# A change to a kernel

A Trainium2 kernel in raw Bass. Each change is traced through the code before it is run; then its result is given, and at the end why.

## The inputs

From the reference program:

~~~python
kernel_name = 'mk_cond_resid_d4_seqx_r4_804f51'
~~~

The reference program's inputs, by name, type and shape:

~~~text
x: float32 [128, 64, 1024]
itok_B_0_15: int32 [128]
itok_B_78_3631: int32 [128]
itok_B_1_7: int32 [128]
itok_B_8_3872: int32 [128]
L0_cond_weights: float32 [16, 64, 64]
L1_cond_log_dt: float32 [64]
L1_cond_C: float32 [64, 64, 2]
L1_cond_log_A_real: float32 [64, 64]
L1_cond_A_imag: float32 [64, 64]
L1_cond_D: float32 [64]
L2_cond_weight: float32 [1024, 1024]
L2_cond_bias: float32 [1024]
L2_cond_lora_a_weights: float32 [8, 16, 1024]
L2_cond_lora_b_weights: float32 [8, 1024, 16]
L2_cond_scaling_factors: float32 [8]
L3_cond_log_dt: float32 [64]
L3_cond_C: float32 [64, 64, 2]
L3_cond_log_A_real: float32 [64, 64]
L3_cond_A_imag: float32 [64, 64]
L3_cond_D: float32 [64]
~~~

## The kernel

This version passes the check below. Parts that the changes do not touch are left out, as marked.

~~~python
import math
from contextlib import ExitStack
import concourse.bass as bass
from concourse import mybir
ALU = mybir.AluOpType
ACT = mybir.ActivationFunctionType
F32 = mybir.dt.float32
F16 = mybir.dt.float16
I32 = mybir.dt.int32
U8 = mybir.dt.uint8
P = 128
B, C, T = 128, 64, 1024
NBLK = T // P
NID, NADAPT, RANK = 16, 8, 16
NMODE = 64
XS, WS = 32.0, 64.0
FS = XS * WS
PAIRS = B // 2
NXIN = 4
GPAIRS = 8
STEPS = PAIRS // GPAIRS
NPART = 4
HG = 4
NG = C // HG
COLS = HG * B
TB = 32
CH = 2 * C // NBLK
KROW = P + T
ROUND = 12582912.0
# ... lines 30 to 35 left out
def at_least(engine, semaphore, value):
    if not (isinstance(value, int) and value <= 0):
        engine.wait_ge(semaphore, value)
def build(nc, x, ids0, len1, ids2, len3, w0, ssm1, ssm3, w2, bias2, lora_a, lora_b, lora_s, out):
    with ExitStack() as ctx:
        def sem(name):
            return ctx.enter_context(nc.semaphore(name))
        def sb(name, shape, dt):
            return ctx.enter_context(nc.sbuf_tensor(name, shape, dt))
        x1_dram = nc.dram_tensor("x1_scratch", [NBLK, P, C, B], F32).ap()
        krow_t = nc.dram_tensor("krow_scratch", [2, C, 2, KROW], F16)
        krow = krow_t.ap()
        ps = ctx.enter_context(nc.psum_tensor("ps", [P, 8, 512], F32))
# ... lines 49 to 52 left out
        adapter_scale = sb("adapter_scale", [P, B], F32)
        biasx = sb("biasx", [P, NBLK], F32)
        mask1 = sb("mask1", [P, NBLK, B], U8)
        past3 = sb("past3", [P, T], U8)
        flip = sb("flip", [P, P], F16)
        gbuf = sb("gbuf", [P, 40 * 256], F32)
# ... lines 59 to 82 stand in the diff
            return part_of(arena, at_kb, kb, dt)
        pick = area(0, 32, F16).rearrange("p (n s d) -> p n s d", n=PAIRS, s=2)
        xin = area(32, 16).rearrange("p (s n t) -> p s n t", s=NXIN, n=GPAIRS)
        xh = area(48, 4, F16).rearrange("p (s n t) -> p s n t", s=2, n=GPAIRS)
        xl = area(52, 4, F16).rearrange("p (s n t) -> p s n t", s=2, n=GPAIRS)
        xq = area(56, 64).rearrange("p (k d b) -> p k d b", k=2, d=C)
# ... lines 89 to 95 stand in the diff
        x2l = area(40, 8, F16).rearrange("p (h k b) -> p h k b", h=HG, k=NBLK)
        x3h = area(48, 8, F16).rearrange("p (h k b) -> p h k b", h=HG, k=NBLK)
        x3l = area(56, 8, F16).rearrange("p (h k b) -> p h k b", h=HG, k=NBLK)
        outt = area(64, 16).rearrange("p (h t) -> p h t", h=HG)
# ... lines 100 to 103 left out
        half_own = small[:, 10:12]
        half_oth = small[:, 12:14]
        act_gate = small[:, 48:49]
        pcol = small[:, 0:1]
        phase_own = small[:, 1:2]
        phase_oth = small[:, 2:3]
        quarter_own = small[:, 3:4]
        quarter_oth = small[:, 4:5]
        rank_scale = small[:, 5:6]
        rank_adapter = small[:, 6:7]
# ... lines 114 to 120 left out
        consts_loaded = sem("consts_loaded")
        iota_done = sem("iota_done")
        ids_loaded = sem("ids_loaded")
        w0_loaded = sem("w0_loaded")
        ssm_loaded = sem("ssm_loaded")
# ... lines 126 to 128 left out
        params_ready = sem("params_ready")
        params_turned = sem("params_turned")
        turned_copied = sem("turned_copied")
        angles_ready = sem("angles_ready")
        sines_ready = sem("sines_ready")
# ... lines 134 to 139 left out
        k_split = sem("k_split")
        krow_stored = sem("krow_stored")
        zeros_ready = sem("zeros_ready")
        w0_ready = sem("w0_ready")
        w0_hi = sem("w0_hi")
        w0_lo = sem("w0_lo")
        pick_cleared = sem("pick_cleared")
        pick_summed = sem("pick_summed")
        pick_hi_copied = sem("pick_hi_copied")
        pick_lo_copied = sem("pick_lo_copied")
        x_loaded = [sem(f"x_loaded{s}") for s in range(4)]
        x_hi = sem("x_hi")
        x_lo = sem("x_lo")
# ... lines 153 to 158 stand in the diff
        w2_ready = sem("w2_ready")
        w2_turned = sem("w2_turned")
        w2_hi = sem("w2_hi")
        w2_lo = sem("w2_lo")
        x1_loaded = [sem(f"x1_loaded{h}") for h in range(HG)]
# ... lines 164 to 168 left out
        g1_turned = sem("g1_turned")
# ... lines 170 to 185 left out
        LOT_B, LOT_A, LOT_W = 0, 1, 2
        x_pairs = x.rearrange("(n q) c t -> (q c) n t", q=2)
        def lot_target(n, part):
            if isinstance(n, int) and n == LOT_B:
                return bt[:, part, :].rearrange("p (m o) -> p m o", m=NBLK)
            if isinstance(n, int) and n == LOT_A:
                return at[:, part, :, :]
            return w2t[:, part, :, bass.ds((n - LOT_W) * P, P)]
# ... lines 194 to 208 stand in the diff
                at_least(sp, x_hi, n - 3)
# ... lines 210 to 233 stand in the diff
                sp.dma_start(tile, src).then_inc((g1_loaded, g3_loaded)[v][h], 16)
            def load_x1(g, h):
                src = x1_dram.rearrange("k p d b -> p d k b")[:, bass.ds(HG * g + h, 1)].rearrange("p o k b -> p (o k) b")
                sp.dma_start(x1f[:, h], src).then_inc(x1_loaded[h], 16)
# ... lines 238 to 258 stand in the diff
                sp.wait_ge(x2_lo, HG * (g - 1) + h + 1)
                load_x1(g, h)
            for h in range(HG):
                reload_first(1, h)
# ... lines 263 to 280 left out
        def _(pool):
            nc.gpsimd.iota(pcoli, [[0, 1]], base=0, channel_multiplier=1).then_inc(iota_done, 1)
            nc.gpsimd.iota(tcoli, [[P, NBLK]], base=P - 1, channel_multiplier=-1).then_inc(iota_done, 1)
            nc.gpsimd.iota(trowi[:, 0:T], [[1, T]], base=0, channel_multiplier=0).then_inc(iota_done, 1)
            nc.gpsimd.memset(ident[:, :], 0.0).then_inc(iota_done, 1)
            nc.gpsimd.memset(flip[:, :], 0.0).then_inc(iota_done, 1)
            pool.wait_ge(iota_done, 5)
            nc.gpsimd.affine_select(out=ident[:, :], in_=ident[:, :], compare_op=ALU.not_equal, fill=1.0, base=0,
                                    pattern=[[-1, P]], channel_multiplier=1).then_inc(iota_done, 1)
            nc.gpsimd.affine_select(out=flip[:, :], in_=flip[:, :], compare_op=ALU.not_equal, fill=1.0 / XS, base=-(P - 1),
# ... lines 291 to 302 stand in the diff
                    for q in range(2):
                        mm = nc.tensor.matmul(ps[q * C:(q + 1) * C, n % 8, e * PAIRS:(e + 1) * PAIRS], src[:, 8 * dgroup + e, :],
                                              onehot[:, :].rearrange("i (n q) -> i q n", q=2)[:, q, :], start=True, stop=True)
                mm.then_inc(pick_summed, 1)
            pe.wait_ge(pick_hi_copied, 8)
            pe.wait_ge(pick_lo_copied, 8)
            def turn_params():
                pe.wait_ge(params_ready, 1)
                nc.tensor.transpose(ps[:, 5, 0:NBLK], bias_rev[0:NBLK, :], ident[0:NBLK, 0:NBLK])
                for n in range(4):
                    mm = nc.tensor.transpose(ps[:, 4, n * P:(n + 1) * P], prm[:, 1024 + n * P:1024 + (n + 1) * P], ident[:, :])
                mm.then_inc(params_turned, 1)
            def sum_k(c):
                pe.wait_ge(tables_ready, c + 1)
                if isinstance(c, int) and c == 0:
                    pe.wait_ge(turned_copied, 1)
                at_least(pe, k_scaled, c)
                for h in range(CH):
                    mm = nc.tensor.matmul(ps[0:TB, 4, h * TB:(h + 1) * TB], turn_own[:, h * TB:(h + 1) * TB],
                                          turn_r[:, h * TB:(h + 1) * TB], start=True, stop=True)
                mm.then_inc(k_summed, 1)
            def turn_lot(n):
                pe.wait_ge(w2_ready, n + 1)
                at_least(pe, w2_hi, n)
                at_least(pe, w2_lo, n)
                for m in range(NBLK):
                    mm = nc.tensor.transpose(ps[:, 6 + m // 4, (m % 4) * P:(m % 4 + 1) * P], wrow_rev[:, m * P:(m + 1) * P],
                                             ident[:, :])
                mm.then_inc(w2_turned, 1)
            def stage0(i, first):
                for m in range(2 * STEPS):
                    n = 2 * STEPS * i + m
                    s = m % 2
                    k, step = m // STEPS, m % STEPS
                    blk = 2 * i + k
                    pe.wait_ge(x_hi, n + 1)
                    pe.wait_ge(x_lo, n + 1)
                    at_least(pe, s0_left_out, n - 1)
                    at_least(pe, s0_right_out, n - 1)
                    for j in range(GPAIRS):
                        o = ps[:, 2 * s + j // 4, (j % 4) * P:(j % 4 + 1) * P]
                        w = pick[:, step * GPAIRS + j]
                        nc.tensor.matmul(o, xh[:, s, j, :], w[:, 0, :], start=True, stop=False)
                        nc.tensor.matmul(o, xh[:, s, j, :], w[:, 1, :], start=False, stop=False)
# ... lines 347 to 366 stand in the diff
            pe.wait_ge(s0_left_out, NBLK * STEPS)
            pe.wait_ge(s0_right_out, NBLK * STEPS)
            pe.wait_ge(k_scaled, NBLK)
            pe.wait_ge(w2_hi, LOT_W + NBLK)
            pe.wait_ge(w2_lo, LOT_W + NBLK)
            def conv1(g, h):
# ... lines 373 to 382 left out
                for d in range(NBLK):
                    for q, (part, xx) in enumerate(products):
                        w = g1[:, h, part, d * P:(d + 1) * P]
                        first, last = d == 0 and q == 0, q == 2
# ... lines 387 to 416 left out
            def conv3(g, h):
# ... lines 418 to 428 left out
                for j in range(NBLK):
                    for xx, parts in ((x3h, (0, 1)), (x3l, (0,))):
                        w = xx[:, h, j, :]
                        for part in parts:
                            first = j == 0 and xx is x3h and part == 0
# ... lines 434 to 462 left out
        def _(act):
            def load_lot(n):
                at_least(act, w2_ready, n)
                if isinstance(n, int) and n == LOT_B:
                    for a in range(NADAPT):
                        act.dma_start(wrow.rearrange("p (k a r) -> p k a r", k=NBLK, a=NADAPT)[:, :, a, :],
                                      lora_b[a].rearrange("(k o) r -> o k r", k=NBLK)).then_inc(wrow_loaded, 16)
                elif isinstance(n, int) and n == LOT_A:
                    act.dma_start(wrow, lora_a.rearrange("a r i -> (a r) i")).then_inc(wrow_loaded, 16)
                else:
                    act.dma_start(wrow, w2[bass.ds((n - LOT_W) * P, P), :]).then_inc(wrow_loaded, 16)
            def store_k(c):
                act.wait_ge(k_split, c + 1)
                rows = krow.rearrange("v h s n -> (v h) s n")[bass.ds(c * CH, CH)]
# ... lines 477 to 479 left out
            for v in range(2):
                rows = slice(v * C, (v + 1) * C)
                log_dt, cc, log_ar, a_imag, dd = ssm[v]
                act.dma_start(prm[rows, 0:1], log_dt.rearrange("(h o) -> h o", o=1)).then_inc(ssm_loaded, 16)
                act.dma_start(prm[rows, 64:128], log_ar).then_inc(ssm_loaded, 16)
                act.dma_start(prm[rows, 128:192], a_imag).then_inc(ssm_loaded, 16)
                act.dma_start(prm[rows, 192:320], cc.rearrange("h n r -> h (n r)")).then_inc(ssm_loaded, 16)
                act.dma_start(prm[0:1, 320 + v * C:320 + (v + 1) * C], dd.rearrange("(o h) -> o h", o=1)).then_inc(ssm_loaded, 16)
            load_lot(LOT_B)
            for a in range(NADAPT):
                act.dma_start(rank_scale[a * RANK:(a + 1) * RANK, :],
                              lora_s[a:a + 1].rearrange("(o a) -> o a", o=1).to_broadcast([RANK, 1])).then_inc(consts_loaded, 16)
            act.dma_start(biasn[0:NBLK, :], bias2.rearrange("(k o) -> k o", k=NBLK)).then_inc(consts_loaded, 16)
# ... lines 493 to 500 stand in the diff
                for q in range(2):
                    rows = slice(q * C, (q + 1) * C)
# ... lines 503 to 512 stand in the diff
            def chunk_sines(c):
                act.wait_ge(table_angles, c + 1)
                nc.scalar.activation(turn_r, turn_r, ACT.Sin, bias=phase_own, scale=-TURN)
                nc.scalar.activation(turn_own, turn_own, ACT.Sin, bias=phase_own, scale=-TURN)
                nc.scalar.activation(turn_oth, turn_oth, ACT.Sin, bias=phase_oth, scale=-TURN)
                nc.scalar.activation(angle_r, angle_r, ACT.Exp)
                nc.scalar.activation(angle_l, angle_l, ACT.Exp).then_inc(table_sines, 1)
            def scale_k(c):
                act.wait_ge(k_summed, c + 1)
                nc.scalar.activation(kf[0:TB, :], ps[0:TB, 4, :], ACT.Copy, scale=WS).then_inc(k_scaled, 1)
            def lot_hi(n):
                act.wait_ge(w2_turned, n + 1)
                nc.scalar.activation(act_gate, pcol, ACT.Copy)
                nc.scalar.activation(lot_target(n, 0), turned_tiles(n), ACT.Copy,
                                     scale=WS).then_inc(w2_hi, 1)
            def split_hi(i, m):
# ... lines 529 to 540 stand in the diff
            def stage0(i, first):
                for m in range(2 * STEPS):
                    k, step = m // STEPS, m % STEPS
                    blk = 2 * i + k
                    split_hi(i, m)
# ... lines 546 to 583 stand in the diff
                nc.scalar.activation(x2h[:, h], x1f[:, h], ACT.Copy, scale=XS / FS).then_inc(x2_hi, 1)
            for h in range(HG):
                x1_split_hi(0, h)
# ... lines 587 to 613 left out
        def _(dve):
            step = [0]
            def link(ins):
                step[0] += 1
                ins.then_inc(dve_step, 1)
                dve.wait_ge(dve_step, step[0])
            ts, tt, stt = nc.vector.tensor_scalar, nc.vector.tensor_tensor, nc.vector.scalar_tensor_tensor
            dve.wait_ge(iota_done, 3)
            dve.wait_ge(ids_loaded, 64)
# ... lines 623 to 661 stand in the diff
                link(ts(t1, src, 1.0 / math.log(2.0), ROUND, ALU.mult, ALU.add))
                link(ts(t1, t1, ROUND, None, ALU.subtract))
                link(stt(t2, t1, -LN2_HI, src, ALU.mult, ALU.add))
                link(stt(t2, t1, -LN2_LO, t2, ALU.mult, ALU.add))
                link(ts(t3, t2, 1.0 / 5040, None, ALU.mult))
                for c in (720, 120, 24, 6, 2, 1):
                    link(stt(t3, t3, 1.0 / c, t2, ALU.add, ALU.mult))
                link(ts(t3, t3, 1.0, None, ALU.add))
                link(ts(t1.bitcast(I32), t1, 127.0, 8388608.0, ALU.add, ALU.mult))
                link(tt(dst, t3, t1, ALU.mult))
            def turns(dst, src, tmp, quarter, phase):
                link(ts(tmp, src, 1.0 / (2 * math.pi), quarter, ALU.mult, ALU.add))
                link(ts(tmp, tmp, ROUND, ROUND, ALU.add, ALU.subtract))
                link(stt(dst, tmp, -TWO_PI_HI, src, ALU.mult, ALU.add))
                link(stt(dst, tmp, -TWO_PI_LO, dst, ALU.mult, ALU.add))
                link(ts(dst, dst, phase, PI_CLAMP, ALU.add, ALU.min))
                link(ts(dst, dst, -PI_CLAMP, None, ALU.max))
            dt = prm[:, 448:449]
# ... lines 680 to 737 stand in the diff
                dve.wait_ge(table_step, NLINK * c + n)
            def param(c, n):
                return turned[:, n, bass.ds(c * CH, CH)].rearrange("p (h o) -> p h o", o=1).to_broadcast([P, CH, TB])
# ... lines 741 to 744 left out
            def right_angles(c):
                at_least(dve, k_summed, c)
                table_link(tt(wide(angle_r), param(c, 1), right_l, ALU.mult), c, 1)
                round_off(turn_r, angle_r, quarter_own, half_own, c, 2)
            def left_angles(c):
                table_link(tt(wide(angle_l), param(c, 1), left_l, ALU.mult), c, 5)
                round_off(turn_own, angle_l, quarter_own, half_own, c, 6)
                round_off(turn_oth, angle_l, quarter_oth, half_oth, c, 9)
            def decays(c):
                tt(wide(angle_r), param(c, 0), right_l, ALU.mult)
                tt(wide(angle_l), param(c, 0), left_l, ALU.mult).then_inc(table_angles, 1)
            def combine(c):
                dve.wait_ge(table_sines, c + 1)
                table_link(tt(turn_r, turn_r, angle_r, ALU.mult), c, 12)
                table_link(tt(wide(turn_own), wide(turn_own), param(c, 2), ALU.mult), c, 13)
                table_link(tt(wide(turn_oth), wide(turn_oth), param(c, 3), ALU.mult), c, 14)
                table_link(tt(turn_own, turn_own, turn_oth, ALU.add), c, 15)
                tt(turn_own, turn_own, angle_l, ALU.mult).then_inc(tables_ready, 1)
# ... lines 763 to 770 left out
            def lot_ready(n):
# ... lines 772 to 775 left out
                if isinstance(n, int) and n == LOT_B:
                    nc.vector.tensor_copy(wrow_rev, wrow).then_inc(w2_ready, 1)
                elif isinstance(n, int) and n == LOT_A:
                    nc.vector.tensor_copy(dst[:, :, ::-1], src).then_inc(w2_ready, 1)
                else:
                    nc.vector.tensor_copy(dst[:, :, ::-1], src).then_inc(w2_rev, 1)
                    dve.wait_ge(w2_rev, n - LOT_W + 1)
                    own = wrow_rev[:, bass.ds((n - LOT_W) * P, P)]
                    stt(own, flip[:, :], XS, own, ALU.mult, ALU.add).then_inc(w2_ready, 1)
            def lot_lo(n):
# ... lines 786 to 794 stand in the diff
                    for part in range(NPART):
                        at_least(dve, x1_stored[k][part], 16 * i)
# ... lines 797 to 802 stand in the diff
                dve.wait_ge(turned_copied, 1)
            def stage0(i, first):
# ... lines 805 to 833 stand in the diff
                            right_angles(blk)
                        if step == 1:
                            left_angles(blk)
# ... lines 837 to 844 left out
                        if step == 7:
                            split_k(blk)
                copy_right(i, 2 * STEPS - 1)
# ... lines 848 to 856 stand in the diff
            dve.wait_ge(masks_ready, NBLK + 1)
            def x1_split_lo(g, h):
                dve.wait_ge(x1_hi, HG * g + h + 1)
                stt(x1l[:, h], x1f[:, h], XS / FS, x1h[:, h], ALU.mult, ALU.subtract).then_inc(x1_lo, 1)
            def take_conv1(g, h):
# ... lines 862 to 864 left out
                nc.vector.copy_predicated(x1f[:, h].rearrange("p k b -> p (k b)"), mask1[:, :, :].rearrange("p k b -> p (k b)"),
                                          ps[:, b0:b0 + 2, :].rearrange("p n c -> p (n c)")).then_inc(c1_out, 1)
            def x2_split_lo(g, h):
                dve.wait_ge(x2_hi, HG * g + h + 1)
                stt(x2l[:, h], x1f[:, h], XS / FS, x2h[:, h], ALU.mult, ALU.subtract).then_inc(x2_lo, 1)
            def conv1(g):
                for h in range(HG):
                    take_conv1(g, h)
                    if h:
                        x2_split_lo(g, h - 1)
# ... lines 875 to 881 stand in the diff
                turn_g1(1, h)
                x1_split_lo(1, h)
            def body(g, more1, more2):
                dve.wait_ge(low_summed, g + 1)
                tt(lowf, ps[:, 7, :].rearrange("p (h b) -> p h b", h=HG),
                   adapter_scale[:, :].rearrange("p (o b) -> p o b", o=1).to_broadcast([P, HG, B]), ALU.mult).then_inc(low_scaled, 1)
# ... lines 888 to 941 left out
~~~

## The check

Each version is built for the chip and then run in the instruction-level simulator with its race detector on. The run must end, and the outputs must be finite and agree with the reference within bounds. A version can fail by a data race, a semaphore race, a deadlock, NaN or inf, wrong values, a read of memory that it has not written, or a refusal by the build. The simulator fills memory that was never written with NaN and refuses most reads of bytes that still belong to an earlier tile.

## Change 1, to the kernel above

~~~diff
--- before.py
+++ after.py
@@ -59,24 +59,19 @@
         def part_of(tile, at_kb, kb, dt=F32):
             v = tile[:, int(at_kb * 256):int((at_kb + kb) * 256)]
             return v if dt == F32 else v.bitcast(dt)
-        g1 = part_of(gbuf, 0, 16, F16).rearrange("p (h s t) -> p h s t", h=HG, s=2)
-        g3 = part_of(gbuf, 16, 16, F16).rearrange("p (h s t) -> p h s t", h=HG, s=2)
+        x1f = part_of(gbuf, 0, 16).rearrange("p (h k b) -> p h k b", h=HG, k=NBLK)
+        g1 = part_of(gbuf, 16, 16, F16).rearrange("p (h s t) -> p h s t", h=HG, s=2)
         g1n = part_of(gbuf, 32, 8, F16).rearrange("p (h s t) -> p h s t", h=2, s=2)
         prm = part_of(gbuf, 0, 8)
-        turned = part_of(gbuf, 8, 2).rearrange("p (n r) -> p n r", n=4)
-        trow = part_of(gbuf, 10, 4)
-        trowi = part_of(gbuf, 14, 4, I32)
-        kf = part_of(gbuf, 14, 2)
-        kh = part_of(gbuf, 16, 1, F16)
-        kl = part_of(gbuf, 17, 1, F16)
-        biasn = part_of(gbuf, 18, 0.5)
-        bias_rev = part_of(gbuf, 18.5, 0.5)
-        angle_r, angle_l, turn_r, turn_own, turn_oth = [part_of(gbuf, 19 + 2 * n, 2) for n in range(5)]
-        wrow = part_of(gbuf, 29, 4)
-        wrow_rev = part_of(gbuf, 33, 4)
-        ids = part_of(gbuf, 37, 1.5, I32).rearrange("p (n b) -> p n b", n=3)
-        idf = part_of(gbuf, 38.5, 1.5).rearrange("p (n b) -> p n b", n=3)
+        angle_r, angle_l, turn_r, turn_own, turn_oth = [part_of(gbuf, 16 + 2 * n, 2) for n in range(5)]
+        turned = part_of(gbuf, 26, 2).rearrange("p (n r) -> p n r", n=4)
+        kf = part_of(gbuf, 28, 2)
+        kh = part_of(gbuf, 30, 1, F16)
+        kl = part_of(gbuf, 31, 1, F16)
+        wrow = part_of(gbuf, 32, 4)
+        wrow_rev = part_of(gbuf, 36, 4)
         small = sb("small", [P, 64], F32)
+        steps = sb("steps", [P, 2 * TB], F32)
         d_row = sb("d_row", [1, 2 * C], F32)
         arena = sb("arena", [P, 120 * 256], F32)
         def area(at_kb, kb, dt=F32):
@@ -89,7 +84,13 @@
         w0n = area(56, 16)
         w0h = area(72, 8, F16)
         w0l = area(80, 8, F16)
-        x1f = area(0, 16).rearrange("p (h k b) -> p h k b", h=HG, k=NBLK)
+        trow = area(88, 4)
+        trowi = area(92, 4, I32)
+        ids = area(96, 1.5, I32).rearrange("p (n b) -> p n b", n=3)
+        idf = area(97.5, 1.5).rearrange("p (n b) -> p n b", n=3)
+        biasn = area(99, 0.5)
+        bias_rev = area(99.5, 0.5)
+        g3 = area(0, 16, F16).rearrange("p (h s t) -> p h s t", h=HG, s=2)
         x1h = area(16, 8, F16).rearrange("p (h k b) -> p h k b", h=HG, k=NBLK)
         x1l = area(24, 8, F16).rearrange("p (h k b) -> p h k b", h=HG, k=NBLK)
         x2h = area(32, 8, F16).rearrange("p (h k b) -> p h k b", h=HG, k=NBLK)
@@ -153,6 +154,7 @@
         s0_summed = sem("s0_summed")
         s0_left_out = sem("s0_left_out")
         s0_right_out = sem("s0_right_out")
+        x1_kept = sem("x1_kept")
         x1_stored = [[sem(f"x1_stored{k}{part}") for part in range(NPART)] for k in range(2)]
         wrow_loaded = sem("wrow_loaded")
         w2_rev = sem("w2_rev")
@@ -194,15 +196,19 @@
         def turned_tiles(n):
             tiles = ps[:, 6:8, :].rearrange("p q (m o) -> p (q m) o", m=4)
             return tiles if isinstance(n, int) and n == LOT_A else tiles[:, :, ::-1]
+        def half_cols(tile, half):
+            return tile[0:NID, :].rearrange("i (c d) -> i c d", d=C)[:, :, half * (C // 2):(half + 1) * (C // 2)]
         def wide(tile):
             return tile.rearrange("p (h l) -> p h l", h=CH)
         block = ctx.enter_context(nc.Block())
         @block.sync
         def _(sp):
-            sp.dma_start(w0n[0:NID, :], w0.rearrange("i c d -> i (c d)")).then_inc(w0_loaded, 16)
             for n, row in enumerate((ids0, len1, ids2)):
                 sp.dma_start(ids[:, n, :], row.rearrange("(o b) -> o b", o=1).to_broadcast([P, B])).then_inc(ids_loaded, 16)
             sp.dma_start(len3i, len3.rearrange("(b o) -> b o", o=1)).then_inc(ids_loaded, 16)
+            for quarter in range(4):
+                cols = slice(quarter * (C * C // 4), (quarter + 1) * (C * C // 4))
+                sp.dma_start(w0n[0:NID, cols], w0.rearrange("i c d -> i (c d)")[:, cols]).then_inc(w0_loaded, 16)
             def load_x(i, m):
                 k, g = m // STEPS, m % STEPS
                 n = 2 * STEPS * i + m
@@ -210,24 +216,22 @@
                 at_least(sp, x_lo, n - 3)
                 t0 = (2 * i + k) * P
                 sp.dma_start(xin[:, m % 4], x_pairs[:, g * GPAIRS:(g + 1) * GPAIRS, bass.ds(t0, P)]).then_inc(x_loaded[m % 4], 16)
-            def store_x1(i, k):
+            def store_x1(i, k, part):
                 sp.wait_ge(s0_left_out, (2 * i + k + 1) * STEPS)
                 sp.wait_ge(s0_right_out, (2 * i + k + 1) * STEPS)
-                for part in range(NPART):
-                    d0 = part * (C // NPART)
-                    sp.dma_start(x1_dram[bass.ds(2 * i + k, 1), :, d0:d0 + C // NPART, :].rearrange("o p d b -> (o p) (d b)"),
-                                 xq[:, k, d0:d0 + C // NPART].rearrange("p d b -> p (d b)")).then_inc(x1_stored[k][part], 16)
+                d0, d1 = max(HG, part * (C // NPART)), (part + 1) * (C // NPART)
+                sp.dma_start(x1_dram[bass.ds(2 * i + k, 1), :, d0:d1, :].rearrange("o p d b -> (o p) (d b)"),
+                             xq[:, k, d0:d1].rearrange("p d b -> p (d b)")).then_inc(x1_stored[k][part], 16)
+            STORE_AT = {3: 0, 4: 1, 6: 2, 7: 3}
             def stage0(i, first):
                 for m in range(2 * STEPS):
+                    k, step = m // STEPS, m % STEPS
                     load_x(i, m)
-                    if m == 3 and not first:
-                        store_x1(i - 1, 1)
-                    if m == STEPS + 3:
-                        store_x1(i, 0)
+                    if step in STORE_AT and not (first and k == 0):
+                        store_x1(*((i, 0) if k else (i - 1, 1)), STORE_AT[step])
             stage0(0, True)
             with sp.Fori(1, NBLK // 2) as i:
                 stage0(i, False)
-            store_x1(NBLK // 2 - 1, 1)
             def load_g(v, g, h):
                 tile = (g1n[:, h % 2], g3[:, h])[v]
                 src = bass.AP(krow_t, (HG * g + h) * (2 * KROW) + v * (C * 2 * KROW) + 1, [[1, P], [KROW, 2], [1, T]])
@@ -238,21 +242,21 @@
             def load_g1(g, h):
                 at_least(sp, g1_turned, HG * g + h - 1)
                 load_g(0, g, h)
-            sp.wait_ge(krow_stored, 16 + 32 * NBLK)
+            sp.wait_ge(krow_stored, 16 + 32)
             sp.wait_ge(w2_lo, LOT_W + NBLK)
             for h in range(2):
                 load_g1(0, h)
+            for part in range(NPART):
+                store_x1(NBLK // 2 - 1, 1, part)
+            for h in range(2, HG):
+                load_g1(0, h)
             sp.wait_ge(s0_summed, NBLK * STEPS)
+            sp.wait_ge(krow_stored, 16 + 32 * NBLK)
+            for h in range(HG):
+                load_g(1, 0, h)
             for part in range(NPART):
                 for k in range(2):
                     sp.wait_ge(x1_stored[k][part], 16 * NBLK // 2)
-                if part == 0:
-                    for h in range(HG):
-                        load_x1(0, h)
-            for h in range(2, HG):
-                load_g1(0, h)
-            for h in range(HG):
-                load_g(1, 0, h)
             def reload_first(g, h):
                 load_g1(g, h)
                 sp.wait_ge(x2_hi, HG * (g - 1) + h + 1)
@@ -291,12 +295,22 @@
                                     pattern=[[1, P]], channel_multiplier=1).then_inc(iota_done, 1)
             nc.gpsimd.memset(zrow[:, :], 0.0).then_inc(zeros_ready, 1)
             nc.gpsimd.memset(area(0, 32), 0.0).then_inc(pick_cleared, 1)
+            def split_lo(i, m):
+                pool.wait_ge(x_hi, 2 * STEPS * i + m + 1)
+                nc.gpsimd.tensor_tensor(xl[:, m % 2, :, ::-1], xin[:, m % 4], xh[:, m % 2, :, ::-1],
+                                        ALU.subtract).then_inc(x_lo, 1)
+            for m in range(2 * STEPS):
+                split_lo(0, m)
+            with pool.Fori(1, NBLK // 2) as i:
+                for m in range(2 * STEPS):
+                    split_lo(i, m)
         @block.tensor
         def _(pe):
-            pe.wait_ge(w0_hi, 1)
-            pe.wait_ge(w0_lo, 1)
             for n in range(16):
                 dgroup, part = n // 2, n % 2
+                if n % 8 == 0:
+                    pe.wait_ge(w0_hi, n // 8 + 1)
+                    pe.wait_ge(w0_lo, n // 8 + 1)
                 at_least(pe, (pick_hi_copied, pick_lo_copied)[part], dgroup - 3)
                 src = (w0h, w0l)[part][0:NID, :].rearrange("i (c d) -> i d c", d=C)
                 for e in range(8):
@@ -347,20 +361,18 @@
                         mm = nc.tensor.matmul(o, xl[:, s, j, :], w[:, 0, :], start=False, stop=True)
                     mm.then_inc(s0_summed, 1)
                     if first and k == 0:
-                        if step == 1:
+                        if step == 0:
                             turn_lot(LOT_B)
-                        if step == 4:
-                            turn_params()
+                        if step == 3:
                             turn_lot(LOT_A)
-                        if step == 6:
+                        if step == 5:
                             turn_lot(LOT_W)
-                        if step == 7:
-                            sum_k(0)
-                    else:
-                        if step == 4:
-                            turn_lot(blk + LOT_W)
-                        if step == 6:
-                            sum_k(blk)
+                    elif step == 4:
+                        turn_lot(blk + LOT_W)
+                    if step == 6:
+                        sum_k(blk)
+            pe.wait_ge(iota_done, 7)
+            turn_params()
             stage0(0, True)
             with pe.Fori(1, NBLK // 2) as i:
                 stage0(i, False)
@@ -493,8 +505,12 @@
             act.wait_ge(zeros_ready, 1)
             act.dma_start(krow.rearrange("v h s n -> (v h) s n")[:, :, 0:P],
                           zrow[:, :].bitcast(F16).rearrange("p (s n) -> p s n", s=2)).then_inc(krow_stored, 16)
+            act.wait_ge(angles_ready, 1)
+            nc.scalar.activation(prm[:, 640:832], prm[:, 640:832], ACT.Sin).then_inc(sines_ready, 1)
+            nc.scalar.activation(prm[:, 832:896], prm[:, 512:576], ACT.Tanh, scale=0.5).then_inc(sines_ready, 1)
             act.wait_ge(w0_ready, 1)
-            nc.scalar.activation(w0h[0:NID, :], w0n[0:NID, :], ACT.Copy, scale=WS).then_inc(w0_hi, 1)
+            for half in range(2):
+                nc.scalar.activation(half_cols(w0h, half), half_cols(w0n, half), ACT.Copy, scale=FS).then_inc(w0_hi, 1)
             act.wait_ge(pick_cleared, 1)
             for dgroup in range(8):
                 act.wait_ge(pick_summed, 2 * dgroup + 1)
@@ -503,10 +519,6 @@
                     e = nc.scalar.activation(pick[rows, :, 0, q * C + 8 * dgroup:q * C + 8 * dgroup + 8],
                                              ps[rows, 2 * dgroup % 8, :].rearrange("p (e n) -> p n e", e=8), ACT.Copy)
                 e.then_inc(pick_hi_copied, 1)
-            def param_sines():
-                act.wait_ge(angles_ready, 1)
-                nc.scalar.activation(prm[:, 640:832], prm[:, 640:832], ACT.Sin).then_inc(sines_ready, 1)
-                nc.scalar.activation(prm[:, 832:896], prm[:, 512:576], ACT.Tanh, scale=0.5).then_inc(sines_ready, 1)
             def copy_turned():
                 act.wait_ge(params_turned, 1)
                 nc.scalar.activation(turned.rearrange("p n r -> p (n r)"), ps[:, 4, :], ACT.Copy).then_inc(turned_copied, 1)
@@ -529,12 +541,13 @@
                 n = 2 * STEPS * i + m
                 act.wait_ge(x_loaded[m % 4], 4 * 16 * i + 16 * (m // 4 + 1))
                 at_least(act, s0_summed, n - 1)
-                nc.scalar.activation(xh[:, m % 2, :, ::-1], xin[:, m % 4], ACT.Copy, scale=XS).then_inc(x_hi, 1)
+                nc.scalar.activation(xh[:, m % 2, :, ::-1], xin[:, m % 4], ACT.Copy).then_inc(x_hi, 1)
             def copy_left(i, m):
                 k, g = m // STEPS, m % STEPS
                 if g == 0:
                     for part in range(NPART):
                         at_least(act, x1_stored[k][part], 16 * i)
+                    at_least(act, x1_kept, 2 * i + k - 1)
                 act.wait_ge(s0_summed, 2 * STEPS * i + m + 1)
                 nc.scalar.activation(xq[:, k, :, 16 * g:16 * g + 8], ps[:, 2 * (m % 2), :].rearrange("p (b d) -> p d b", d=C),
                                      ACT.Copy).then_inc(s0_left_out, 1)
@@ -546,38 +559,38 @@
                     if m:
                         copy_left(i, m - 1)
                     if first and k == 0:
+                        if step == 0:
+                            copy_turned()
                         if step == 1:
                             load_lot(LOT_A)
-                        if step == 2:
-                            param_sines()
                             lot_hi(LOT_B)
+                        if step == 3:
+                            load_lot(LOT_W)
                         if step == 4:
-                            load_lot(LOT_W)
-                        if step == 5:
-                            copy_turned()
                             lot_hi(LOT_A)
-                        if step == 7:
+                        if step == 6:
                             lot_hi(LOT_W)
-                            chunk_sines(0)
-                            scale_k(0)
                     else:
                         if step == 0:
                             load_lot(blk + LOT_W)
                         if step == 2:
                             store_k(blk - 1)
-                        if step == 3:
-                            chunk_sines(blk)
                         if step == 5:
                             lot_hi(blk + LOT_W)
-                        if step == 7:
-                            scale_k(blk)
+                    if step == 3:
+                        chunk_sines(blk)
+                    if step == 7:
+                        scale_k(blk)
                 copy_left(i, 2 * STEPS - 1)
             stage0(0, True)
             with act.Fori(1, NBLK // 2) as i:
                 stage0(i, False)
             store_k(NBLK - 1)
             def x1_split_hi(g, h):
-                act.wait_ge(x1_loaded[h], 16 * (g + 1))
+                if isinstance(g, int) and g == 0:
+                    act.wait_ge(x1_kept, NBLK)
+                else:
+                    act.wait_ge(x1_loaded[h], 16 * g)
                 nc.scalar.activation(x1h[:, h], x1f[:, h], ACT.Copy, scale=XS / FS).then_inc(x1_hi, 1)
             def x2_split_hi(g, h):
                 act.wait_ge(c1_out, HG * g + h + 1)
@@ -623,39 +636,14 @@
             nc.vector.tensor_copy(idf[:, :, :], ids[:, :, :])
             link(nc.vector.tensor_copy(pcol, pcoli))
             ts(onehot[:, :], idf[0:NID, 0, :], pcol[0:NID, :], None, ALU.is_equal)
-            dve.wait_ge(w0_loaded, 16)
-            diag = w0n[0:NID, 0:C * C]
-            diag = bass.AP(diag.tensor, diag.offset, [diag.ap[0], [C + 1, C]])
-            ts(diag, diag, 1.0, None, ALU.add).then_inc(w0_ready, 1)
             nc.vector.tensor_copy(tcol, tcoli)
             nc.vector.tensor_copy(trow[:, :], trowi[:, :])
             link(nc.vector.tensor_copy(len3f, len3i))
+            nc.vector.tensor_copy(steps[:, 0:TB], trow[:, 0:TB])
+            nc.vector.tensor_copy(steps[:, TB:2 * TB], trow.rearrange("p (l s) -> p l s", s=TB)[:, :, 0])
             for k in range(NBLK):
                 ts(mask1[:, k, :], idf[:, 1, :], tcol[:, k:k + 1], None, ALU.is_gt).then_inc(masks_ready, 1)
-            dve.wait_ge(w0_hi, 1)
-            stt(w0l[0:NID, :], w0n[0:NID, :], WS, w0h[0:NID, :], ALU.mult, ALU.subtract).then_inc(w0_lo, 1)
             ts(past3[:, :], trow[:, :], len3f, None, ALU.is_ge).then_inc(masks_ready, 1)
-            link(ts(rank_adapter, pcol, 1.0 / RANK, -0.5 + 0.5 / RANK, ALU.mult, ALU.add))
-            link(ts(rank_adapter, rank_adapter, ROUND, ROUND, ALU.add, ALU.subtract))
-            dve.wait_ge(consts_loaded, 16 * (NADAPT + 1))
-            link(ts(rank_scale, rank_scale, XS / FS, None, ALU.mult))
-            ts(adapter_scale[:, :], idf[:, 2, :], rank_adapter, rank_scale, ALU.is_equal, ALU.mult)
-            nc.vector.tensor_copy(bias_rev[0:NBLK, ::-1], biasn[0:NBLK, :])
-            link(ts(quarter_own, pcol, float(C), 0.25, ALU.is_lt, ALU.mult))
-            link(ts(quarter_oth, quarter_own, -1.0, 0.25, ALU.mult, ALU.add))
-            for n, (half, quarter) in enumerate(((half_own, quarter_own), (half_oth, quarter_oth))):
-                ts(half[:, 0:1], quarter, 0.5, None, ALU.subtract)
-                ts(half[:, 1:2], quarter, 0.5, None, ALU.add)
-            link(ts(phase_own, quarter_own, 2 * math.pi, None, ALU.mult))
-            link(ts(phase_oth, quarter_oth, 2 * math.pi, None, ALU.mult))
-            dve.wait_ge(pick_cleared, 1)
-            for dgroup in range(8):
-                dve.wait_ge(pick_summed, 2 * dgroup + 2)
-                for q in range(2):
-                    rows = slice(q * C, (q + 1) * C)
-                    e = nc.vector.tensor_copy(pick[rows, :, 1, q * C + 8 * dgroup:q * C + 8 * dgroup + 8],
-                                              ps[rows, (2 * dgroup + 1) % 8, :].rearrange("p (e n) -> p n e", e=8))
-                e.then_inc(pick_lo_copied, 1)
             def col(n, w=64):
                 return prm[:, 64 * n:64 * n + w]
             def exp_exact(dst, src, w, t1, t2, t3):
@@ -680,58 +668,84 @@
             t = [col(n) for n in range(16, 32)]
             ar, ai = t[0], col(2)
             re, im = col(8), col(9)
-            def params_first():
-                dve.wait_ge(ssm_loaded, 160)
-                exp_exact(prm[:, 448:449], prm[:, 0:1], 1, prm[:, 449:450], prm[:, 450:451], prm[:, 451:452])
-                exp_exact(t[0], col(1), 64, t[1], t[2], t[3])
-                link(ts(re, ar, dt, -1.0, ALU.mult, ALU.mult))
-                link(ts(im, ai, dt, None, ALU.mult))
-                link(ts(ar, ar, -1.0, None, ALU.mult))
-                link(ts(t[4], im, 0.5, None, ALU.mult))
-                turns(col(10), im, t[5], 0.0, 0.0)
-                link(ts(col(14), col(10), 1.0 / (2 * math.pi), None, ALU.mult))
-                turns(col(11), im, t[5], 0.25, math.pi / 2)
-                turns(col(12), t[4], t[5], 0.0, 0.0)
-                exp_exact(t[6], re, 64, t[1], t[2], t[3])
-                tt(t[5], ar, ar, ALU.mult).then_inc(angles_ready, 1)
-                link(tt(t[4], ai, ai, ALU.mult))
-                link(tt(t[4], t[4], t[5], ALU.add))
-                link(nc.vector.reciprocal(t[7], t[4]))
-            def params_rest():
-                dve.wait_ge(sines_ready, 2)
-                sin, cos, sinh2, tanh = col(10), col(11), col(12), col(13)
-                link(ts(t[1], t[6], 1.0, None, ALU.add))
-                link(tt(t[1], t[1], tanh, ALU.mult))
-                link(tt(t[1], t[1], cos, ALU.mult))
-                link(tt(t[2], sinh2, sinh2, ALU.mult))
-                link(stt(t[1], t[2], -2.0, t[1], ALU.mult, ALU.add))
-                link(tt(t[2], t[6], sin, ALU.mult))
-                cr = prm[:, 192:320].rearrange("p (n r) -> p r n", r=2)[:, 0, :]
-                ci = prm[:, 192:320].rearrange("p (n r) -> p r n", r=2)[:, 1, :]
-                def complex_mult(o_re, o_im, a_re, a_im, b_re, b_im, t1):
-                    link(tt(o_re, a_re, b_re, ALU.mult))
-                    link(tt(t1, a_im, b_im, ALU.mult))
-                    link(tt(o_re, o_re, t1, ALU.subtract))
-                    link(tt(o_im, a_re, b_im, ALU.mult))
-                    link(tt(t1, a_im, b_re, ALU.mult))
-                    link(tt(o_im, o_im, t1, ALU.add))
-                complex_mult(t[8], t[9], cr, ci, t[1], t[2], t[3])
-                link(ts(t[10], ai, -1.0, None, ALU.mult))
-                complex_mult(t[11], t[12], t[8], t[9], ar, t[10], t[3])
-                link(tt(t[11], t[11], t[7], ALU.mult))
-                link(tt(t[12], t[12], t[7], ALU.mult))
-                big = prm[:, 1024:1536]
-                nc.vector.tensor_copy(big[:, 0:64], re)
-                nc.vector.tensor_copy(big[:, 64:128], re)
-                nc.vector.tensor_copy(big[:, 128:192], col(14))
-                nc.vector.tensor_copy(big[:, 192:256], col(14))
-                ts(big[:, 256:320], t[11], 2.0, None, ALU.mult)
-                ts(big[:, 320:384], t[11], -2.0, None, ALU.mult)
-                ts(big[:, 384:448], t[12], -2.0, None, ALU.mult)
-                ts(big[:, 448:512], t[12], -2.0, None, ALU.mult)
-                ts(d_row[0:1, :], prm[0:1, 320:448], 1.0, WS, ALU.add, ALU.mult).then_inc(params_ready, 1)
-            right_l = trow[:, 0:TB].rearrange("p (o l) -> p o l", o=1).to_broadcast([P, CH, TB])
-            left_l = trow.rearrange("p (o l s) -> p o l s", o=1, s=TB)[:, :, :, 0].to_broadcast([P, CH, TB])
+            dve.wait_ge(ssm_loaded, 160)
+            exp_exact(prm[:, 448:449], prm[:, 0:1], 1, prm[:, 449:450], prm[:, 450:451], prm[:, 451:452])
+            exp_exact(t[0], col(1), 64, t[1], t[2], t[3])
+            link(ts(re, ar, dt, -1.0, ALU.mult, ALU.mult))
+            link(ts(im, ai, dt, None, ALU.mult))
+            link(ts(ar, ar, -1.0, None, ALU.mult))
+            link(ts(t[4], im, 0.5, None, ALU.mult))
+            turns(col(10), im, t[5], 0.0, 0.0)
+            link(ts(col(14), col(10), 1.0 / (2 * math.pi), None, ALU.mult))
+            turns(col(11), im, t[5], 0.25, math.pi / 2)
+            turns(col(12), t[4], t[5], 0.0, 0.0)
+            exp_exact(t[6], re, 64, t[1], t[2], t[3])
+            tt(t[5], ar, ar, ALU.mult).then_inc(angles_ready, 1)
+            link(tt(t[4], ai, ai, ALU.mult))
+            link(tt(t[4], t[4], t[5], ALU.add))
+            link(nc.vector.reciprocal(t[7], t[4]))
+            dve.wait_ge(w0_loaded, 64)
+            diag = w0n[0:NID, 0:C * C]
+            diag = bass.AP(diag.tensor, diag.offset, [diag.ap[0], [C + 1, C]])
+            ts(diag, diag, 1.0, None, ALU.add).then_inc(w0_ready, 1)
+            link(ts(rank_adapter, pcol, 1.0 / RANK, -0.5 + 0.5 / RANK, ALU.mult, ALU.add))
+            link(ts(rank_adapter, rank_adapter, ROUND, ROUND, ALU.add, ALU.subtract))
+            dve.wait_ge(consts_loaded, 16 * (NADAPT + 1))
+            link(ts(rank_scale, rank_scale, XS / FS, None, ALU.mult))
+            ts(adapter_scale[:, :], idf[:, 2, :], rank_adapter, rank_scale, ALU.is_equal, ALU.mult)
+            nc.vector.tensor_copy(bias_rev[0:NBLK, ::-1], biasn[0:NBLK, :])
+            link(ts(quarter_own, pcol, float(C), 0.25, ALU.is_lt, ALU.mult))
+            link(ts(quarter_oth, quarter_own, -1.0, 0.25, ALU.mult, ALU.add))
+            for n, (half, quarter) in enumerate(((half_own, quarter_own), (half_oth, quarter_oth))):
+                ts(half[:, 0:1], quarter, 0.5, None, ALU.subtract)
+                ts(half[:, 1:2], quarter, 0.5, None, ALU.add)
+            link(ts(phase_own, quarter_own, 2 * math.pi, None, ALU.mult))
+            link(ts(phase_oth, quarter_oth, 2 * math.pi, None, ALU.mult))
+            dve.wait_ge(sines_ready, 2)
+            sin, cos, sinh2, tanh = col(10), col(11), col(12), col(13)
+            link(ts(t[1], t[6], 1.0, None, ALU.add))
+            link(tt(t[1], t[1], tanh, ALU.mult))
+            link(tt(t[1], t[1], cos, ALU.mult))
+            link(tt(t[2], sinh2, sinh2, ALU.mult))
+            link(stt(t[1], t[2], -2.0, t[1], ALU.mult, ALU.add))
+            link(tt(t[2], t[6], sin, ALU.mult))
+            cr = prm[:, 192:320].rearrange("p (n r) -> p r n", r=2)[:, 0, :]
+            ci = prm[:, 192:320].rearrange("p (n r) -> p r n", r=2)[:, 1, :]
+            def complex_mult(o_re, o_im, a_re, a_im, b_re, b_im, t1):
+                link(tt(o_re, a_re, b_re, ALU.mult))
+                link(tt(t1, a_im, b_im, ALU.mult))
+                link(tt(o_re, o_re, t1, ALU.subtract))
+                link(tt(o_im, a_re, b_im, ALU.mult))
+                link(tt(t1, a_im, b_re, ALU.mult))
+                link(tt(o_im, o_im, t1, ALU.add))
+            complex_mult(t[8], t[9], cr, ci, t[1], t[2], t[3])
+            link(ts(t[10], ai, -1.0, None, ALU.mult))
+            complex_mult(t[11], t[12], t[8], t[9], ar, t[10], t[3])
+            link(tt(t[11], t[11], t[7], ALU.mult))
+            link(tt(t[12], t[12], t[7], ALU.mult))
+            big = prm[:, 1024:1536]
+            nc.vector.tensor_copy(big[:, 0:64], re)
+            nc.vector.tensor_copy(big[:, 64:128], re)
+            nc.vector.tensor_copy(big[:, 128:192], col(14))
+            nc.vector.tensor_copy(big[:, 192:256], col(14))
+            ts(big[:, 256:320], t[11], 2.0, None, ALU.mult)
+            ts(big[:, 320:384], t[11], -2.0, None, ALU.mult)
+            ts(big[:, 384:448], t[12], -2.0, None, ALU.mult)
+            ts(big[:, 448:512], t[12], -2.0, None, ALU.mult)
+            ts(d_row[0:1, :], prm[0:1, 320:448], 1.0, WS, ALU.add, ALU.mult).then_inc(params_ready, 1)
+            for half in range(2):
+                dve.wait_ge(w0_hi, half + 1)
+                stt(half_cols(w0l, half), half_cols(w0n, half), FS, half_cols(w0h, half), ALU.mult, ALU.subtract).then_inc(w0_lo, 1)
+            dve.wait_ge(pick_cleared, 1)
+            for dgroup in range(8):
+                dve.wait_ge(pick_summed, 2 * dgroup + 2)
+                for q in range(2):
+                    rows = slice(q * C, (q + 1) * C)
+                    e = nc.vector.tensor_copy(pick[rows, :, 1, q * C + 8 * dgroup:q * C + 8 * dgroup + 8],
+                                              ps[rows, (2 * dgroup + 1) % 8, :].rearrange("p (e n) -> p n e", e=8))
+                e.then_inc(pick_lo_copied, 1)
+            right_l = steps[:, 0:TB].rearrange("p (o l) -> p o l", o=1).to_broadcast([P, CH, TB])
+            left_l = steps[:, TB:2 * TB].rearrange("p (o l) -> p o l", o=1).to_broadcast([P, CH, TB])
             NLINK = 16
             def table_link(ins, c, n):
                 ins.then_inc(table_step, 1)
@@ -786,9 +800,6 @@
                 dve.wait_ge(w2_hi, n + 1)
                 stt(lot_target(n, 1), turned_tiles(n), WS, lot_target(n, 0),
                     ALU.mult, ALU.subtract).then_inc(w2_lo, 1)
-            def split_lo(i, m):
-                dve.wait_ge(x_hi, 2 * STEPS * i + m + 1)
-                stt(xl[:, m % 2, :, ::-1], xin[:, m % 4], XS, xh[:, m % 2, :, ::-1], ALU.mult, ALU.subtract).then_inc(x_lo, 1)
             def copy_right(i, m):
                 k, g = m // STEPS, m % STEPS
                 if g == 0:
@@ -797,6 +808,12 @@
                 dve.wait_ge(s0_summed, 2 * STEPS * i + m + 1)
                 nc.vector.tensor_copy(xq[:, k, :, 16 * g + 8:16 * g + 16],
                                       ps[:, 2 * (m % 2) + 1, :].rearrange("p (b d) -> p d b", d=C)).then_inc(s0_right_out, 1)
+            def keep_x1(i, k):
+                blk = 2 * i + k
+                dve.wait_ge(s0_left_out, (blk + 1) * STEPS)
+                dve.wait_ge(s0_right_out, (blk + 1) * STEPS)
+                ts(x1f[:, :, bass.ds(blk, 1), :].rearrange("p h o b -> p (h o) b"), xq[:, k, 0:HG, :], 1.0, None,
+                   ALU.mult).then_inc(x1_kept, 1)
             def turned_bias():
                 dve.wait_ge(params_turned, 1)
                 ts(biasx[:, :], ps[:, 5, 0:NBLK], XS, None, ALU.mult)
@@ -805,29 +822,28 @@
                 for m in range(2 * STEPS):
                     k, step = m // STEPS, m % STEPS
                     blk = 2 * i + k
-                    split_lo(i, m)
                     if m:
                         copy_right(i, m - 1)
+                    if step == 1 and not (first and k == 0):
+                        keep_x1(*((i, 0) if k else (i - 1, 1)))
                     if first and k == 0:
                         if step == 0:
                             lot_ready(LOT_B)
+                            turned_bias()
+                            right_angles(0)
                         if step == 1:
-                            params_first()
+                            left_angles(0)
                         if step == 2:
+                            decays(0)
+                            lot_ready(LOT_A)
                             lot_lo(LOT_B)
-                        if step == 3:
-                            params_rest()
-                            lot_ready(LOT_A)
+                        if step == 4:
+                            lot_ready(LOT_W)
+                            combine(0)
                         if step == 5:
                             lot_lo(LOT_A)
-                            lot_ready(LOT_W)
                         if step == 7:
                             lot_lo(LOT_W)
-                            turned_bias()
-                            right_angles(0)
-                            left_angles(0)
-                            decays(0)
-                            combine(0)
                             split_k(0)
                     else:
                         if step == 0:
@@ -848,9 +864,12 @@
             stage0(0, True)
             with dve.Fori(1, NBLK // 2) as i:
                 stage0(i, False)
+            keep_x1(NBLK // 2 - 1, 1)
             def turn_g1(g, h):
                 dve.wait_ge(g1_loaded[h], 16 * (g + 1))
                 at_least(dve, c1_summed, HG * (g - 1) + h + 1)
+                if isinstance(g, int) and g == 0 and h == HG - 1:
+                    dve.wait_ge(krow_stored, 16 + 32 * NBLK)
                 nc.vector.tensor_copy(g1[:, h].rearrange("p s (d t) -> p (s d) t", t=P)[:, :, ::-1],
                                       g1n[:, h % 2].rearrange("p s (d t) -> p (s d) t", t=P)).then_inc(g1_turned, 1)
             gate = small[:, 40:40 + 2 * HG]
@@ -875,7 +894,6 @@
                 x2_split_lo(g, HG - 1)
             for h in range(HG):
                 turn_g1(0, h)
-            for h in range(HG):
                 x1_split_lo(0, h)
             conv1(0)
             for h in range(HG):
~~~

### Trace

1. Hunks in order.
- Layout: `x1f` moves to gbuf 0–16 KB, `g1` to 16–32, the chunk tables to 16–32, `wrow`/`wrow_rev` to 32–40. `steps` is new.
- Arena: `trow`, `trowi`, `ids`, `idf`, `biasn`, `bias_rev` go to 88–100 KB, `g3` to 0–16.
- New semaphore `x1_kept`; new helper `half_cols`.
- SP: ids first, w0 in four DMAs, `store_x1` one part at a time without d 0..3, reordered tail with `krow_stored` 16+32.
- Pool: takes `split_lo`. PE: w0 halves, early `turn_params`, moved lot steps.
- ACT: early sines, w0 halves at FS, unscaled `xh`, moved steps, `x1_kept` waits.
- DVE: reordered prologue, `keep_x1`, moved steps, `turn_g1` with an added krow wait.

2. Early layout. Could the new arena tenants at 88–100 KB be overwritten while needed? `xq` with k=1 covers 88–120. Its first writes are `copy_left(0, 8)` and `copy_right(0, 8)`, both after `s0_summed` 9. Readers of `trow`, `ids` and `idf` are DVE instructions issued before the DVE pick copies, and PE waits `pick_lo_copied` 8 before stage 0. `bias_rev` is read by PE in `turn_params`, ahead of stage 0. Angles later read `steps`, filled with trow[0:32] and every 32nd value, so `trow` is not read late. `xq` with k=0 covers 56–88, where w0n, w0h and w0l lie; their last readers are the pick matmuls and w0_lo. Closed by `pe.wait_ge(pick_lo_copied, 8)`.

3. w0. Four DMAs give 64 and DVE waits `w0_loaded, 64`, the full total. PE at n=0 waits one half, at n=8 the second; n=0..7 are dgroups 0..3, d 0..31, exactly `half_cols(…, 0)`. Scale: w0 times 2048 with x unscaled gives the same FS product; 2048·(1+w) lies well inside fp16 for moderate w. The low part of x falls partly among fp16 subnormals, spacing 2^-24, which costs little.

4. Prologue cycle? DVE raises `angles_ready`, then `w0_ready`, then waits `sines_ready` 2. ACT waits `angles_ready`, does the sines, then waits `w0_ready`, then writes both w0_hi halves. DVE next raises `params_ready`, then waits w0_hi. PE runs the picks, waits `iota_done` 7 (five plus two selects), then `turn_params`, whose `params_ready` is already raised. No circle.

5. Block 0 by hand.
- m=0: PE does `turn_lot(LOT_B)`; DVE readied it. ACT copies bank 4 while DVE reads bank 5. `turned_bias` waits `turned_copied` before `right_angles(0)`.
- m=1: ACT loads LOT_A after `w2_ready` 1, then `lot_hi(LOT_B)`.
- m=2: DVE `decays`, `lot_ready(LOT_A)`, `lot_lo(LOT_B)`.
- m=3: PE `turn_lot(LOT_A)` needs w2_ready 2, w2_hi 1, w2_lo 1, all met. ACT loads LOT_W, then sines after `table_angles` 1.
- m=4: DVE `lot_ready(LOT_W)`, `combine(0)`; ACT `lot_hi(LOT_A)`.
- m=5: PE `turn_lot(LOT_W)` needs w2_hi 2 and w2_lo 2; DVE gives the latter at m=5 after `copy_right(4)`, which needs s0_summed 5, already given.
- m=6: PE `sum_k(0)` with tables_ready 1. m=7: `scale_k(0)`, then `split_k(0)`.
Later blocks keep lots at 4 and k at 6. No hang appears.

6. Pool `split_lo`. Operands are SBUF only, so the engine's lack of PSUM access does not matter. Who protects `xl[m%2]`? Pool waits x_hi n+1; ACT raised it only after s0_summed n-1, so PE has finished tile n-2. Who protects `xh` from ACT while Pool reads it? The rewrite at n+2 needs s0_summed n+1, which PE gives only after x_lo n+1. `xin` is guarded by SP's x_hi and x_lo n-3. Each Pool core reads and writes its own partitions, so the core-skew hazard stated by the Trainium skill's GPSIMD Engine Reference does not arise.

7. `keep_x1`. At m=9 of i it keeps block 2i, needing s0_left_out 8(2i+1), which ACT reaches at its m=8. At m=1 of i≥1 it keeps block 2i-1. `x1f` rows begin to overwrite `prm` only after `params_turned`. ACT may overwrite xq[k] for block b only after `at_least(act, x1_kept, 2 * i + k - 1)`, that is b-1, which covers b-2. Final: eight increments, and `x1_split_hi(0, h)` waits NBLK=8.

8. Stores. Block (i,0) goes out at m=11,12,14,15; (i-1,1) at m=3,4,6,7; the last block in the tail. Each `x1_stored[k][part]` gets four DMAs, 64 = 16·NBLK//2. Part 0 stores d 4..15; d 0..3 in DRAM are never loaded, as `load_x1` starts at g=1 with `x1_loaded` 16·g. The totals agree.

9. `krow_stored` 48 on SP. Chunk 0 holds 16 (v,h) rows, so v=0, h 0..3 are covered; v=1 loads wait for 272. Could chunk 1's increments fill the 48? That turns on whether `split_k(1)` waits for chunk 0's store before overwriting the single `kh`/`kl` pair; those lines are left out. The Trainium skill's DMA page warns that increments of DMAs in flight together on one semaphore mix, so this is the riskiest count, but no printed line shows two chunks in flight.

10. Tail aliases. `load_g1(0, 0)` and `(0, 1)` overwrite wrow and wrow_rev after w2_lo 10, all lots done. `g1` h=0..2 (16–28 KB) overwrites angle tables and `turned`; DVE writes there after `split_k(7)`, which follows sum_k(7). h=3 (28–32) covers kf, kh, kl, and `dve.wait_ge(krow_stored, 16 + 32 * NBLK)` waits for the last store. `load_g1(0, 2)` waits g1_turned 1, given by DVE before it needs anything further from SP.

11. `g3` over pick waits s0_summed 64; x1h and x1l wait x1_kept 8, later still. Do `x3l` (56–64) and `outt` (64–80) overrun pending xq stores, now that group 0 skips the DRAM load? Before `body`, DVE runs `x1_split_lo(1, h)`, which needs x1_hi from `x1_loaded` 16, loaded after SP's waits on every `x1_stored`. Writes following that point are ordered; the conv3 lines themselves are left out.

12. Space grows by `steps`, 256 bytes per partition; a total cannot be formed.

13. Weighing: no printed line shows a fault. The riskiest new access is `turn_g1` writing over kh/kl, closed by the added full krow wait; the early 48 wait and left-out placements (such as `zrow`) remain the doubt. Forecast: the check should pass.

Verdict before the run: it passes the check (chance of passing: 77 in 100).

### Result

The version passed the check.

## Why change 1 passed

A near version failed with a data race:

~~~text
RaceCondition: Single-core race (core 0)
WRITE(gbuf) without proper synchronization with prior op READ(gbuf) that updates krow_stored to 256, but this WRITE only waited on krow_stored >= 240. The prior op is SDMA packets on HWDGE queue of Activation (qActDynamicHW) engines 0,1,2,3,4,5,6,7,8,9,10,11,12,13,14,15 (#51 on engine 0).
Prior Instruction I-5067 : ACT DMACopy wait:S[k_split]>=8 out=[dt.float16@krow_scratch_set+258176:[[32, 32], [2304, 16], [1, 32]]] in=[dt.float16@gbuf_set+15360:[[20480, 32], [32, 16], [1, 32]]] queue=qActDynamicHW mode=Copy oob_is_err=True cce_op=AluOpType.bypass single_packet=False ant_dge_precooked=True  update:S[krow_stored]+=16
[cut]
~~~

From that version to this one:

~~~diff
--- before.py
+++ after.py
@@ -869,4 +869,6 @@
                 dve.wait_ge(g1_loaded[h], 16 * (g + 1))
                 at_least(dve, c1_summed, HG * (g - 1) + h + 1)
+                if isinstance(g, int) and g == 0 and h == HG - 1:
+                    dve.wait_ge(krow_stored, 16 + 32 * NBLK)
                 nc.vector.tensor_copy(g1[:, h].rearrange("p s (d t) -> p (s d) t", t=P)[:, :, ::-1],
                                       g1n[:, h % 2].rearrange("p s (d t) -> p (s d) t", t=P)).then_inc(g1_turned, 1)
~~~

The easiest place to break is the fourth `g1` slot. The new layout puts `g1` at 16–32 KB of `gbuf`, 4 KB per head, so h=3 fills 28–32 KB, where `kf`, `kh` and `kl` lie. SP now begins the g1 loads after `sp.wait_ge(krow_stored, 16 + 32)`, which is one chunk's store. The old full wait of 272 no longer stands ahead of them.

So `turn_g1(0, 3)` could write over `kh` and `kl` while the last chunk's store still reads them. `dve.wait_ge(krow_stored, 16 + 32 * NBLK)` closes this: 16 + 32·8 = 272, both last DMAs included.

The near version differs only by that condition and wait. Its message names a store gated on `k_split` >= 8, reading `gbuf` at fp16 offset 15360. That is byte 30720, or 30 KB, the start of `kh`. The store raises `krow_stored` to 256, while the write had waited only for 240. The writer's line is cut; it is likely `turn_g1(0, 3)`.

The rule comes from the message: a compute engine's overwrite must be synchronized with the prior DMA that reads the buffer, here by a wait for the full `krow_stored` count. The Trainium skill's DMA page agrees that only the full count shows a DMA finished.

On a chip. No chip run of this version is shown, and a pass in the simulator leaves that open.

The trace in hindsight. The forecast was right. Step 10 decided it: it placed h=3 over `kf`, `kh`, `kl` at 28–32 KB and quoted the 272 wait that the near version lacks. 

Step 9 left open whether chunk 1 could help fill the early 48, since `split_k` is left out. The near message bears on this: its writer had already waited for 240 = 16 + 32·7, likely in `split_k(7)`, so chunks are likely kept apart. The pass settles that count in the simulator only. Step 11 partly rested on unprinted conv3 lines; step 12 could form no total, and the build accepted the space.

To carry over. When a full semaphore wait is cut to its first chunk so loads can start early, find every overwrite of the stored source buffers that follows the last chunk's store and check that it is still ordered after that store, as by a wait for the final count.
